# A change to a kernel

A Trainium2 kernel in Tile for eight cores. Each change is traced through the code before it is run; then its result is given, and at the end why.

## The inputs

From the reference program:

~~~python
kernel_name = 'mk_conv_preact_d1_conv_nchw512_483e7f'
_drawn_inputs = setup_float32
def setup_float32(seed: int = 0):
    np.random.seed(seed)
    _w = jnp.asarray
    def _rec_inputs():
        import jax
        import jax.numpy as jnp
        _gk = jax.random.key(0)
        x = -0.0006322 + 1.001 * jax.random.normal(jax.random.fold_in(_gk, 1), (2, 512, 53, 53), jnp.float32)
        return x
    x = _rec_inputs()
    def _L0_conv_setup():
        import jax, jax.numpy as jnp
        import numpy as np
        B, C, H, W = (2, 512, 53, 53)
        N_HEADS = 8
        D_HEAD = C // N_HEADS
        key = jax.random.key(0)
        k1, k2, k3, k4 = jax.random.split(key, 4)
        scale = D_HEAD ** (-0.5)
        return {'x': jax.random.normal(k1, (B, C, H, W), dtype=jnp.float32), 'w_in': jax.random.normal(k2, (3 * C, C), dtype=jnp.float32) * 0.02, 'pos_h': jax.random.normal(k3, (H, D_HEAD), dtype=jnp.float32) * scale, 'pos_w': jax.random.normal(k4, (W, D_HEAD), dtype=jnp.float32) * scale}
    _L0_conv_all = _L0_conv_setup()
    _L0_conv_in = {k: v for k, v in _L0_conv_all.items() if k in ('w_in', 'pos_h', 'pos_w', )}
    del _L0_conv_all
    return {
        "x": x,
        "L0_conv_w_in": _L0_conv_in["w_in"],
        "L0_conv_pos_h": _L0_conv_in["pos_h"],
        "L0_conv_pos_w": _L0_conv_in["pos_w"],
    }
def setup_float32(seed=0):
    import zlib
    import numpy as np
    out = dict(_drawn_inputs(seed))
    spreads = {}
    factors = {'L0_conv_pos_h': 8.0, 'L0_conv_pos_w': 8.0}
    for name, (base, spread) in spreads.items():
        noise = np.random.default_rng([zlib.crc32(name.encode()), seed]).standard_normal(out[name].shape)
        drawn = base * np.exp(spread * noise) if base else spread * noise
        out[name] = jnp.asarray(drawn.astype(out[name].dtype))
    for name, factor in factors.items():
        out[name] = (out[name] * factor).astype(out[name].dtype)
    return out
def setup_inputs():
    return {k: jnp.asarray(v).astype(jnp.bfloat16) for k, v in setup_float32(0).items()}
~~~

## The kernel

This version passes the check below.

~~~python
import concourse.bass as bass
from concourse import mybir
FP32 = mybir.dt.float32
BF16 = mybir.dt.bfloat16
ALU = mybir.AluOpType
ACTF = mybir.ActivationFunctionType
ET = mybir.EngineType
HW = 2809
HWP = 2816
NJ = 22
IB = [(0, 512), (512, 512), (1024, 512), (1536, 512), (2048, 505), (2553, 256)]
CH = [(0, 512), (512, 512), (1024, 512), (1536, 512), (2048, 512), (2560, 256)]
SHIFT = 44.0
DV = 1864
WARM = 6
def input_shard_spec():
    return {"x": ("core_a", None, None, None)}
def kernel(tc, ins, outs):
    nc = tc.nc
    x, w_in, pos_h, pos_w = ins["x"], ins["L0_conv_w_in"], ins["L0_conv_pos_h"], ins["L0_conv_pos_w"]
    out = outs[0]
    pid = nc.partition_id()
    xv = x[:, :, :, :].rearrange("b (t p) h w -> p (b t) (h w)", p=128)
    outv = out[:, :, :, :].rearrange("b (t p) h w -> p (b t) (h w)", p=128)
    hp = pid % 4
    with (
        tc.tile_pool(name="const", bufs=1) as cp,
        tc.tile_pool(name="big", bufs=1) as big,
        tc.tile_pool(name="ptile", bufs=31) as pp,
        tc.tile_pool(name="psum_s", bufs=12) as sp,
        tc.tile_pool(name="fin", bufs=1) as fin,
        tc.tile_pool(name="pss", bufs=2, space=bass.MemoryType.PSUM) as pss,
        tc.tile_pool(name="psb", bufs=1, space=bass.MemoryType.PSUM) as psb,
    ):
        evs = [big.tile([128, 8, n], BF16, name=f"ev{k}") for k, (_, n) in enumerate(IB)]
        r2 = cp.tile([128, 8, 2], FP32, name="r2")
        xt = big.tile([128, 4, HWP], BF16, name="xt")
        xo = big.tile([128, HW], BF16, name="xo")
        wrs = [pp.tile([128, 2, 512], BF16, name="P") for _ in range(2)]
        wr = [wrs[0][:, 0, :], wrs[0][:, 1, :], wrs[1][:, 0, :]]
        ph = cp.tile([53, 2, 64], BF16, name="ph")
        pw = cp.tile([53, 2, 64], BF16, name="pw")
        ident = cp.tile([128, 128], BF16, name="ident")
        gB = cp.tile([128, 128], FP32, name="gB")
        epst = cp.tile([128, 1], FP32, name="epst")
        vaug = big.tile([128, NJ, 2, 64], BF16, name="vaug")
        ones = cp.tile([128, 2, 64], BF16, name="ones")
        wT = big.tile([128, 4, 384], BF16, name="wT")
        wS = big.tile([128, 4, 384], BF16, name="wS")
        embT = big.tile([128, HWP], FP32, name="embT")
        phT = cp.tile([128, 53], FP32, name="phT")
        pwT = cp.tile([128, 53], FP32, name="pwT")
        qT = big.tile([128, HWP], BF16, name="qT")
        kT = big.tile([128, HWP], BF16, name="kT")
        bqv = cp.tile([128, 2], FP32, name="bqv")
        scr = pp.tile([128, 2, 512], BF16, name="P")[:].rearrange("p a b -> p (a b)")
        def B(i, shape, dt, name):
            return psb.tile(shape, dt, name=name, tag=f"b{i}")
        with tc.collective(replica_groups=[list(range(8))], shared_outs=[e[:] for e in evs] + [r2[:]], sems=7) as cc, \
                tc.manual_schedule(engines={ET.PE, ET.DVE, ET.Activation, ET.Pool}):
            nc.scalar.preload_act_table_set("natural_log_exp_and_others")
            nc.scalar.dma_start(out=ph[:], in_=pos_h[:, :].unsqueeze(1).broadcast_to([53, 2, 64]))
            nc.scalar.dma_start(out=pw[:], in_=pos_w[:, :].unsqueeze(1).broadcast_to([53, 2, 64]))
            nc.sync.dma_start(out=xo[:, 0:DV], in_=xv[:, bass.ds(hp, 1), 0:DV])
            nc.sync.dma_start(out=xo[:, DV:HW], in_=xv[:, bass.ds(hp, 1), DV:HW])
            for g in (1, 0, 2):
                nc.sync.dma_start(out=wr[g], in_=w_in[bass.ds(hp * 128 + g * 512, 128), :])
            nc.sync.dma_start(out=xt[:, :, 0:512], in_=xv[:, :, 0:512])
            nc.vector.memset(ident[:], 1.0)
            nc.vector.memset(gB[:], DV / (16.0 * HW))
            nc.vector.memset(epst[:], 1e-5)
            nc.vector.memset(ones[:], 1.0)
            nc.vector.memset(embT[:, HW:HWP], 0.0)
            nc.gpsimd.affine_select(out=ident[:], in_=ident[:], compare_op=ALU.is_equal, fill=0.0, base=0,
                                    pattern=[[-1, 128]], channel_multiplier=1)
            gBv = gB[:].rearrange("p (a b) -> p a b", b=16)
            nc.gpsimd.affine_select(out=gBv, in_=gBv, compare_op=ALU.is_ge, fill=0.0, base=0,
                                    pattern=[[-16, 8], [0, 16]], channel_multiplier=1)
            nc.gpsimd.affine_select(out=gBv, in_=gBv, compare_op=ALU.is_ge, fill=0.0, base=15,
                                    pattern=[[16, 8], [0, 16]], channel_multiplier=-1)
            nc.gpsimd.affine_select(out=ones[:, 1, :], in_=ones[:, 1, :], compare_op=ALU.is_ge, fill=0.0,
                                    base=HW - 128 * (NJ - 1) - 1, pattern=[[0, 64]], channel_multiplier=-1)
            for i, (src, dst) in enumerate(((ph, phT), (pw, pwT))):
                pt2 = B(i, [128, 1024], BF16, "ptp")
                nc.tensor.transpose(pt2[:, 0:53], src[:].rearrange("p a b -> p (a b)"), ident[0:53, 0:53])
                nc.scalar.activation(dst[:], pt2[:, 0:53], ACTF.Copy, scale=0.125)
            def emb_rows(r0, rn):
                nc.gpsimd.tensor_tensor(
                    out=embT[:, r0 * 53:(r0 + rn) * 53].rearrange("p (a b) -> p a b", b=53),
                    in0=phT[:, r0:r0 + rn].unsqueeze(2).broadcast_to([128, rn, 53]),
                    in1=pwT[:].unsqueeze(1).broadcast_to([128, rn, 53]), op=ALU.add)
            emb_rows(0, 10)
            emb_rows(10, 22)
            bst = cp.tile([128, 4, 6], FP32, name="bst")
            mv = cp.tile([128, 2], FP32, name="mv")
            asum = cp.tile([128, 2], FP32, name="asum")
            gst = cp.tile([128, 2], FP32, name="gst")
            mr = cp.tile([128, 2], FP32, name="mr")
            nv = cp.tile([128, 1], FP32, name="nv")
            rm = cp.tile([128, 4, 2], FP32, name="rm")
            mb = cp.tile([128, 4], BF16, name="mb")
            q4 = DV // 4
            for ci in range(4):
                nc.vector.bn_stats(bst[:, ci, :], xo[:, ci * q4:(ci + 1) * q4])
            nc.scalar.activation(scr[:, 0:HW - DV], xo[:, DV:HW], ACTF.Identity, scale=1.0 / DV, accum_out=asum[:, 0:1])
            nc.scalar.activation(scr[:, 0:HW - DV], xo[:, DV:HW], ACTF.Square, scale=DV ** -0.5, accum_out=asum[:, 1:2])
            nc.vector.bn_aggr(mv[:], bst[:].rearrange("p a b -> p (a b)"))
            nc.vector.scalar_tensor_tensor(out=mv[:, 1:2], in0=mv[:, 0:1], scalar=mv[:, 0:1], in1=mv[:, 1:2],
                                           op0=ALU.mult, op1=ALU.add)
            wtp = []
            for g in (1, 0, 2):
                pt = B(g, [128, 2, 4, 128], BF16, "wtp")
                for t in range(4):
                    nc.tensor.transpose(pt[:, 0, t, :], wr[g][:, t * 128:(t + 1) * 128], ident[:])
                wtp.append((g, pt))
            gp = B(3, [128, 512], FP32, "gp")
            nc.tensor.matmul(gp[:, 0:2], lhsT=gB[:], rhs=mv[:], start=True, stop=False)
            nc.tensor.matmul(gp[:, 0:2], lhsT=gB[:], rhs=asum[:], start=False, stop=True)
            nc.vector.tensor_copy(gst[:], gp[:, 0:2])
            nc.vector.scalar_tensor_tensor(out=nv[:], in0=gst[:, 0:1], scalar=gst[:, 0:1], in1=gst[:, 1:2],
                                           op0=ALU.mult, op1=ALU.subtract)
            nc.scalar.activation(nv[:], nv[:], ACTF.Ln, scale=-1.0, bias=epst[:])
            nc.scalar.activation(mr[:, 1:2], nv[:], ACTF.Exp, scale=-0.5)
            nc.vector.tensor_copy(mr[:, 0:1], gst[:, 0:1])
            for c0, cn in ((512, 1024), (1536, HW - 1536)):
                nc.vector.tensor_copy(xt[:, 0, c0:c0 + 1], gst[:, 0:1])
                nc.sync.dma_start(out=xt[:, :, c0:c0 + cn], in_=xv[:, :, c0:c0 + cn])
            inc = cc.remote_dma_broadcast_einops(r2[:], mr[:], remote_sem=cc.sems[6], repeat="R p f -> S p R f")
            cc.wait_inc(cc.sems[6], inc, acquire=[r2[:]])
            for g, pt in wtp:
                nc.vector.tensor_copy(wT[:, :, g * 128:(g + 1) * 128], pt[:, 0, :, :])
            wu = pss.tile([128, 2, 512], FP32, name="S")
            for _ in range(WARM):
                nc.tensor.matmul(wu[:, 0, :], lhsT=ident[:], rhs=xt[:, 0, 0:512], start=True, stop=True)
            nc.gpsimd.tensor_copy(rm[:], r2[:, bass.ds((pid // 4) * 4, 4), :])
            emb_rows(32, 21)
            nc.gpsimd.memset(xt[:, :, HW:HWP], 0.0)
            for t in range(4):
                if t == 3:
                    nc.scalar.activation(wS[:, t, 0:256], wT[:, t, 0:256], ACTF.Copy, scale=rm[:, t, 1:2])
                else:
                    nc.vector.tensor_scalar(wS[:, t, 0:256], wT[:, t, 0:256], rm[:, t, 1:2], None, op0=ALU.mult)
            nc.vector.tensor_scalar(mb[:], rm[:, :, 0], -1.0, None, op0=ALU.mult)
            nc.scalar.activation(wS[:, 3, 256:384], wT[:, 3, 256:384], ACTF.Copy, scale=rm[:, 3, 1:2])
            def mm_q(qp, c0, cn):
                for t in range(4):
                    nc.tensor.matmul(qp, lhsT=wS[:, t, 0:128], rhs=xt[:, t, c0:c0 + cn], start=(t == 0), stop=(t == 3))
            def mm_k(kp, c0, cn):
                for t in range(4):
                    nc.tensor.matmul(kp, lhsT=wS[:, t, 128:256], rhs=xt[:, t, c0:c0 + cn], start=(t == 0), stop=(t == 3))
            def ev_k(kp, c0, cn):
                nc.vector.scalar_tensor_tensor(out=kT[:, c0:c0 + cn], in0=kp, scalar=8.0, in1=embT[:, c0:c0 + cn],
                                               op0=ALU.mult, op1=ALU.add)
            def bias(bp, col, w0):
                for t in range(4):
                    nc.tensor.matmul(bp[:, 0:1], lhsT=wS[:, t, w0:w0 + 128], rhs=mb[:, t:t + 1], start=(t == 0), stop=(t == 3))
                nc.vector.tensor_copy(bqv[:, col:col + 1], bp[:, 0:1])
            def halves(w0, c, b, evac):
                c0, cn = CH[c]
                p = [None]
                def half(t0):
                    if t0 == 0:
                        p[0] = B(b() if callable(b) else b, [128, 512], FP32, "pj")
                    for t in (t0, t0 + 1):
                        nc.tensor.matmul(p[0][:, 0:cn], lhsT=wS[:, t, w0:w0 + 128], rhs=xt[:, t, c0:c0 + cn],
                                         start=(t == 0), stop=(t == 3))
                    did(0.53 * cn / 512, 1)
                    if t0:
                        evac(p[0][:, 0:cn], c0, cn)
                        dve(0.64, tm["pe"])
                return [lambda: half(0), lambda: half(2)]
            def ev_q(qp, c0, cn):
                nc.vector.tensor_scalar(qT[:, c0:c0 + cn], qp, bqv[:, 0:1], None, op0=ALU.add)
            vtile = {}
            def t_v(j):
                c, jj = divmod(j, 4)
                if jj == 0:
                    vtile[c] = B(free_bank(), [128, 4, 128], FP32, "vp")
                vp = vtile[c]
                for t in range(4):
                    nc.tensor.matmul(vp[:, jj, :], lhsT=xt[:, t, j * 128:(j + 1) * 128], rhs=wS[:, t, 256:384],
                                     start=(t == 0), stop=(t == 3))
                did(0.27, 1)
                if jj == 3 or j == NJ - 1:
                    n = jj + 1
                    nc.vector.tensor_copy(vaug[:, c * 4:c * 4 + n, :, :],
                                          vp[:, 0:n, :].rearrange("p a (h d) -> p a h d", h=2))
                    vready[c] = dve(0.6, tm["pe"])
            steps = []
            for k, (i0, n) in enumerate(IB):
                per = 2 if n == 256 else 1
                for j0 in range(0, NJ, per):
                    steps.append((k, j0, per))
            nst = len(steps)
            def paired(s):
                k, j0, per = steps[s]
                return (j0 // per) % 2 == 1 and j0 < NJ - 2 - (4 if k == len(IB) - 1 else 0)
            def covered(s):
                return paired(s) or (s + 1 < nst and steps[s + 1][0] == steps[s][0] and paired(s + 1))
            Pt, St, acc, lac = {}, {}, {}, {}
            def emit_S(s):
                k, j0, per = steps[s]
                i0, n = IB[k]
                S = pss.tile([128, 2, 512], FP32, name="S")
                for jj in range(per):
                    j = j0 + jj
                    for c in range(2):
                        for h in range(2):
                            o = slice(64 * h, 64 * h + 64)
                            nc.tensor.matmul(S[64 * c:64 * c + 64, h, jj * n:jj * n + n],
                                             lhsT=kT[o, j * 128 + 64 * c:j * 128 + 64 * c + 64],
                                             rhs=qT[o, i0:i0 + n], start=True, stop=True)
                P = pp.tile([128, 2, 512], BF16, name="P")
                nc.scalar.activation(P[:, :, 0:per * n], S[:, :, 0:per * n], ACTF.Exp, bias=-SHIFT)
                Pt[s] = P
            def emit_sum(s):
                k, j0, per = steps[s]
                m = IB[k][1] * per
                t = sp.tile([128, 2, 512], BF16, name="ps")
                nc.vector.tensor_tensor(out=t[:, :, 0:m], in0=Pt[s - 1][:, :, 0:m], in1=Pt[s][:, :, 0:m], op=ALU.add)
                St[s] = t
            def emit_av(s):
                k, j0, per = steps[s]
                n = IB[k][1]
                if j0 == 0:
                    acc[k] = [B(r, [128, 512], FP32, "acc") for r in range(2)]
                for jj in range(per):
                    j = j0 + jj
                    if k == len(IB) - 1:
                        for h in range(2):
                            nc.tensor.matmul(acc[k][0][64 * h:64 * h + 64, 0:n], lhsT=vaug[:, j, h, :],
                                             rhs=Pt[s][:, h, jj * n:jj * n + n], start=(j == 0), stop=(j == NJ - 1))
                        continue
                    for r in range(2):
                        rr = slice(64 * r, 64 * r + 64)
                        for h in range(2):
                            nc.tensor.matmul(acc[k][r][64 * h:64 * h + 64, 0:n], lhsT=vaug[rr, j, h, :],
                                             rhs=Pt[s][rr, h, jj * n:jj * n + n], start=(j == 0), stop=(j == NJ - 1))
            def emit_l(s):
                k, j0, per = steps[s]
                n = IB[k][1]
                single = not paired(s)
                src = Pt[s] if single else St[s]
                if k not in lac:
                    lac[k] = [B(2 + r, [128, 512], FP32, "lac") for r in range(2)]
                    first = True
                else:
                    first = False
                for u in range(per):
                    end = single and j0 + u == NJ - 1
                    if k == len(IB) - 1:
                        for h in range(2):
                            nc.tensor.matmul(lac[k][0][64 * h:64 * h + 64, 0:n], lhsT=ones[:, 1 if end else 0, :],
                                             rhs=src[:, h, u * n:u * n + n], start=(first and u == 0), stop=end)
                        continue
                    for r in range(2):
                        rr = slice(64 * r, 64 * r + 64)
                        for h in range(2):
                            nc.tensor.matmul(lac[k][r][64 * h:64 * h + 64, 0:n], lhsT=ones[rr, 1 if end else 0, :],
                                             rhs=src[rr, h, u * n:u * n + n], start=(first and u == 0), stop=end)
            fo, fl = {}, {}
            def join(dst, two, k):
                n = IB[k][1]
                t = fin.tile([128, 512], FP32, name=dst, bufs=2)
                yield 0.6, lambda: nc.vector.tensor_copy(t[:, 0:n], two[0][:, 0:n])
                yield 0.6, lambda: nc.vector.tensor_tensor(out=t[:, 0:n], in0=two[1][:, 0:n], in1=t[:, 0:n], op=ALU.add)
                (fo if dst == "o" else fl)[k] = t
            def fin_tasks(k):
                i0, n = IB[k]
                lastb = k == len(IB) - 1
                oin, ls = fo[k], fl[k]
                o = fin.tile([128, 512], FP32, name="o", bufs=2) if lastb else oin
                rc = fin.tile([128, 512], FP32, name="ls", bufs=2) if lastb else ls
                res = fin.tile([128, 512], BF16, name="res", bufs=2)
                def rec(a, b):
                    nc.vector.reciprocal(rc[:, a:b], ls[:, a:b])
                def mul():
                    nc.vector.tensor_tensor(out=o[:, 0:n], in0=oin[:, 0:n], in1=rc[:, 0:n], op=ALU.mult)
                def send():
                    nc.vector.scalar_tensor_tensor(out=res[:, 0:n], in0=o[:, 0:n], scalar=bqv[:, 1:2], in1=xo[:, i0:i0 + n],
                                                   op0=ALU.add, op1=ALU.add)
                    ev = evs[k]
                    inc = cc.remote_dma_broadcast_einops(ev[:], res[:, 0:n], remote_sem=cc.sems[k], repeat="R p f -> S p R f")
                    cc.wait_inc(cc.sems[k], inc, acquire=[ev[:]])
                    nc.sync.dma_start(out=outv[:, :, i0:i0 + n], in_=ev[:])
                if lastb:
                    def rec_last():
                        nc.scalar.activation(rc[:, 0:n], ls[:, 0:n], ACTF.Ln)
                        nc.scalar.activation(rc[:, 0:n], rc[:, 0:n], ACTF.Exp, scale=-1.0)
                    return [(0.0, rec_last), (0.35, mul), (0.35, send)]
                t = [(0.45, lambda a=a: rec(a, min(a + 64, n))) for a in range(0, n, 64)]
                return t + [(0.6, mul), (0.6, send)]
            kp = B(0, [128, 512], FP32, "kp")
            mm_k(kp[:, 0:256], 0, 256)
            ev_k(kp[:, 0:256], 0, 256)
            bias(B(3, [128, 512], FP32, "bp"), 0, 0)
            qp = B(1, [128, 512], FP32, "qp")
            mm_q(qp[:, 0:512], 0, 512)
            nc.scalar.activation(qT[:, 256:512], qp[:, 256:512], ACTF.Identity, bias=bqv[:, 0:1])
            nc.vector.tensor_scalar(qT[:, 0:256], qp[:, 0:256], bqv[:, 0:1], None, op0=ALU.add)
            kp = B(2, [128, 512], FP32, "kp")
            mm_k(kp[:, 0:256], 256, 256)
            emit_S(0)
            ev_k(kp[:, 0:256], 256, 256)
            emit_S(1)
            for t in range(3):
                nc.vector.tensor_scalar(wS[:, t, 256:384], wT[:, t, 256:384], rm[:, t, 1:2], None, op0=ALU.mult)
            SC, EX = 0.265, 0.904
            tm = {"pe": 0.0, "dve": 0.0, "mode": 0}
            te = {0: EX, 1: 2 * EX}
            vready = {}
            bq = [3, 0, 1, 2]
            cnt = [0]
            def free_bank():
                cnt[0] += 1
                return bq[(cnt[0] - 1) % 4]
            def did(cost, mode=0):
                tm["pe"] += cost + (0.106 if mode != tm["mode"] else 0.0)
                tm["mode"] = mode
            def dve(cost, after):
                tm["dve"] = max(tm["dve"], after + 0.15) + cost
                return tm["dve"] + 0.15
            def t_b():
                bias(B(free_bank(), [128, 512], FP32, "bp"), 1, 256)
                did(0.12, 1)
            proj = []
            def add(deadline, cost, fns):
                for i, fn in enumerate(fns):
                    proj.append((deadline + i, cost, fn))
            for c in range(1, 6):
                add(4 * c - 2.9, 0.55 * CH[c][1] / 512, halves(128, c, free_bank, ev_k))
            for j in range(NJ):
                add(20 + 0.25 * j, 0.27, [lambda j=j: t_v(j)])
            add(18, 0.55, halves(0, 1, free_bank, ev_q))
            add(26, 0.12, [t_b])
            proj.sort(key=lambda t: t[0])
            late = []
            avq, lq, finq = [], [], []
            lready = {}
            nav, nl = {}, {}
            for s2, (k, j0, per) in enumerate(steps):
                avq.append(s2)
                nav[k] = nav.get(k, 0) + 1
                if paired(s2) or not covered(s2):
                    lq.append(s2)
                    nl[k] = nl.get(k, 0) + 1
            avq.reverse()
            lq.reverse()
            afree = [0.0]
            lfree = [0.0]
            def done(k, cntr, free, dst, two):
                cntr[k] -= 1
                if cntr[k]:
                    return
                if k == len(IB) - 1:
                    (fo if dst == "o" else fl)[k] = two[0]
                else:
                    for c, fn in list(join(dst, two, k)):
                        fn()
                        free[0] = dve(c, tm["pe"])
                if free is afree and k + 2 < len(IB):
                    for fn in halves(0, k + 2, 0, ev_q):
                        late.append((22 * (k + 2) - 4, free[0], fn))
                if nav[k] == 0 and nl[k] == 0:
                    finq.extend(fin_tasks(k))
            def run_late():
                late.pop(0)[2]()
                if not late:
                    afree[0] = tm["dve"] + 0.15
            def acost(s2):
                k, j0, per = steps[s2]
                return 0.265 * per * IB[k][1] / 512
            def try_av(force=False):
                if not avq:
                    return None
                s2 = avq[-1]
                k, j0, per = steps[s2]
                if s2 not in te:
                    return None
                if not force and te[s2] + 0.15 > tm["pe"]:
                    return None
                if any(j // 4 not in vready for j in range(j0, j0 + per)):
                    return None
                if not force and ((k == 0 and vready[j0 // 4] > tm["pe"]) or (j0 == 0 and afree[0] > tm["pe"])):
                    return None
                if j0 == 0 and (proj or late):
                    return None
                return s2
            def try_l(force=False):
                if not lq:
                    return None
                s2 = lq[-1]
                if s2 not in te:
                    return None
                k = steps[s2][0]
                if k not in lac and (proj or (not force and lfree[0] > tm["pe"])):
                    return None
                r = lready.get(s2) if paired(s2) else te[s2] + 0.15
                if r is None or (not force and r > tm["pe"]):
                    return None
                return s2
            def run_av():
                s2 = avq.pop()
                emit_av(s2)
                k = steps[s2][0]
                did(acost(s2), 2 if k == len(IB) - 1 else 0)
                done(k, nav, afree, "o", acc[k])
            def run_l():
                s2 = lq.pop()
                emit_l(s2)
                k = steps[s2][0]
                did(acost(s2), 2 if k == len(IB) - 1 else 0)
                done(k, nl, lfree, "ls", lac[k])
            def sums(s):
                if s >= 0 and paired(s):
                    emit_sum(s)
                    lready[s] = dve(0.61, te[s])
            def fill(limit, s):
                while True:
                    a, l = try_av(), try_l()
                    if late and late[0][1] <= tm["pe"]:
                        if tm["pe"] + 0.74 > limit:
                            return
                        run_late()
                        continue
                    if proj:
                        if tm["pe"] + proj[0][1] + (0.1 if tm["mode"] else 0.2) > limit:
                            return
                        proj.pop(0)[2]()
                        continue
                    if a is None and l is None:
                        return
                    if l is not None and (a is None or l <= a):
                        if tm["pe"] + acost(l) > limit:
                            return
                        run_l()
                    else:
                        if tm["pe"] + acost(a) > limit:
                            return
                        run_av()
            for s in range(2, nst):
                sums(s - 2)
                npop = 0
                while finq and npop < 3 and tm["dve"] < te[s - 2] + 0.6:
                    c, fn = finq.pop(0)
                    fn()
                    tm["dve"] = max(tm["dve"], tm["pe"]) + c
                    npop += 1
                while proj and proj[0][0] <= s:
                    proj.pop(0)[2]()
                while late and late[0][0] <= s:
                    run_late()
                while avq and avq[-1] <= s - 29:
                    while late:
                        run_late()
                    if try_av(True) is None:
                        run_l()
                    else:
                        run_av()
                fill(te[s - 1] - SC - 0.25, s)
                emit_S(s)
                k, j0, per = steps[s]
                tm["pe"] = max(tm["pe"], te[s - 2] + 0.12)
                did(SC)
                te[s] = max(te[s - 1], tm["pe"] + 0.22) + 0.05 + 0.8333e-3 * 2 * per * IB[k][1]
            sums(nst - 2)
            sums(nst - 1)
            while finq:
                finq.pop(0)[1]()
            while avq or lq:
                a, l = try_av(True), try_l(True)
                if l is not None and (a is None or l <= a):
                    run_l()
                else:
                    run_av()
            while finq:
                finq.pop(0)[1]()
~~~

## The check

Each version is built for the chip and then run in the instruction-level simulator with its race detector on. The run must end, and the outputs must be finite and agree with the reference within bounds. A version can fail by a data race, a semaphore race, a deadlock, NaN or inf, wrong values, a read of memory that it has not written, or a refusal by the build. The simulator fills memory that was never written with NaN and refuses most reads of bytes that still belong to an earlier tile. Tile gives a tile its slot at its first write; tiles of one tag take their slots in the order in which the code first writes them, while other ready work may be reordered; a deadlock over slots is found when the kernel is built.

## Change 1, to the kernel above

~~~diff
--- before.py
+++ after.py
@@ -175,7 +175,7 @@
             def t_v(j):
                 c, jj = divmod(j, 4)
                 if jj == 0:
-                    vtile[c] = B(free_bank(), [128, 4, 128], FP32, "vp")
+                    vtile[c] = B(free_hi(), [128, 4, 128], FP32, "vp")
                 vp = vtile[c]
                 for t in range(4):
                     nc.tensor.matmul(vp[:, jj, :], lhsT=xt[:, t, j * 128:(j + 1) * 128], rhs=wS[:, t, 256:384],
@@ -263,7 +263,7 @@
                 n = IB[k][1]
                 t = fin.tile([128, 512], FP32, name=dst, bufs=2)
                 yield 0.6, lambda: nc.vector.tensor_copy(t[:, 0:n], two[0][:, 0:n])
-                yield 0.6, lambda: nc.vector.tensor_tensor(out=t[:, 0:n], in0=two[1][:, 0:n], in1=t[:, 0:n], op=ALU.add)
+                yield 0.85, lambda: nc.vector.tensor_tensor(out=t[:, 0:n], in0=two[1][:, 0:n], in1=t[:, 0:n], op=ALU.add)
                 (fo if dst == "o" else fl)[k] = t
             def fin_tasks(k):
                 i0, n = IB[k]
@@ -283,8 +283,9 @@
                     inc = cc.remote_dma_broadcast_einops(ev[:], res[:, 0:n], remote_sem=cc.sems[k], repeat="R p f -> S p R f")
                     cc.wait_inc(cc.sems[k], inc, acquire=[ev[:]])
                     nc.sync.dma_start(out=outv[:, :, i0:i0 + n], in_=ev[:])
-                if lastb:
+                if k >= len(IB) - 2:
                     def rec_last():
+                        te[max(te)] += 0.0 if lastb else 1.05
                         nc.scalar.activation(rc[:, 0:n], ls[:, 0:n], ACTF.Ln)
                         nc.scalar.activation(rc[:, 0:n], rc[:, 0:n], ACTF.Exp, scale=-1.0)
                     return [(0.0, rec_last), (0.35, mul), (0.35, send)]
@@ -314,6 +315,9 @@
             def free_bank():
                 cnt[0] += 1
                 return bq[(cnt[0] - 1) % 4]
+            def free_hi():
+                cnt[0] += 1
+                return 2 + cnt[0] % 2
             def did(cost, mode=0):
                 tm["pe"] += cost + (0.106 if mode != tm["mode"] else 0.0)
                 tm["mode"] = mode
@@ -321,7 +325,7 @@
                 tm["dve"] = max(tm["dve"], after + 0.15) + cost
                 return tm["dve"] + 0.15
             def t_b():
-                bias(B(free_bank(), [128, 512], FP32, "bp"), 1, 256)
+                bias(B(free_hi(), [128, 512], FP32, "bp"), 1, 256)
                 did(0.12, 1)
             proj = []
             def add(deadline, cost, fns):
@@ -330,9 +334,10 @@
             for c in range(1, 6):
                 add(4 * c - 2.9, 0.55 * CH[c][1] / 512, halves(128, c, free_bank, ev_k))
             for j in range(NJ):
-                add(20 + 0.25 * j, 0.27, [lambda j=j: t_v(j)])
+                add(28.5 + 0.45 * j, 0.27, [lambda j=j: t_v(j)])
             add(18, 0.55, halves(0, 1, free_bank, ev_q))
-            add(26, 0.12, [t_b])
+            add(39.5, 0.55, halves(0, 2, free_hi, ev_q))
+            add(42, 0.12, [t_b])
             proj.sort(key=lambda t: t[0])
             late = []
             avq, lq, finq = [], [], []
@@ -358,9 +363,9 @@
                     for c, fn in list(join(dst, two, k)):
                         fn()
                         free[0] = dve(c, tm["pe"])
-                if free is afree and k + 2 < len(IB):
-                    for fn in halves(0, k + 2, 0, ev_q):
-                        late.append((22 * (k + 2) - 4, free[0], fn))
+                if free is afree and k + 3 < len(IB):
+                    for fn in halves(0, k + 3, 0, ev_q):
+                        late.append((22 * (k + 3) - 5, free[0], fn))
                 if nav[k] == 0 and nl[k] == 0:
                     finq.extend(fin_tasks(k))
             def run_late():
@@ -383,7 +388,7 @@
                     return None
                 if not force and ((k == 0 and vready[j0 // 4] > tm["pe"]) or (j0 == 0 and afree[0] > tm["pe"])):
                     return None
-                if j0 == 0 and (proj or late):
+                if j0 == 0 and (late or (proj and proj[0][0] < 28)):
                     return None
                 return s2
             def try_l(force=False):
@@ -453,10 +458,9 @@
                 while avq and avq[-1] <= s - 29:
                     while late:
                         run_late()
-                    if try_av(True) is None:
-                        run_l()
-                    else:
-                        run_av()
+                    while try_av(True) is None:
+                        proj.pop(0)[2]()
+                    run_av()
                 fill(te[s - 1] - SC - 0.25, s)
                 emit_S(s)
                 k, j0, per = steps[s]
~~~

### Trace

**Step 1. The hunks, in order.**
- `t_v` takes the `vp` PSUM tile from `free_hi()` (tags b2, b3) instead of any of b0 to b3.
- `join`: a modelled DVE cost goes from 0.6 to 0.85.
- `fin_tasks`: block 4 also uses `rec_last` (Ln, Exp on ACT) and adds 1.05 to the last `te`.
- `free_hi` is new; it shares `cnt`.
- `t_b` takes its bank from `free_hi`.
- V deadlines become 28.5 + 0.45j. q chunk 2 joins `proj` at 39.5, and `t_b` moves to 42.
- `done` queues chunk k+3 instead of k+2.
- `try_av` may open `acc` while `proj` holds entries with deadline 28 or more.
- The forced loop pops `proj` until an AV is possible; its `run_l()` is gone.

**Step 2. Banks of the projections.**
`proj` sorts as k1 to k5 halves (1.1 to 18.1), q1 (18, 19), V0 to V21 (28.5 to 37.95), q2 (39.5, 40.5), bias (42). `free_bank` serves only k1 to k5 and q1, all below 28: banks 3, 0, 1, 2, 3, 0, which brings `cnt` to 6. `free_hi` then gives V tiles c = 0 to 5 the banks 3, 2, 3, 2, 3, 2, q2 bank 3 and the bias bank 2. When `acc` opens on banks 0 and 1, entries left in `proj` touch only 2 and 3. No clash follows for `acc`.

**Step 3. `lac` and `proj`.**
`lac` uses `B(2 + r, ...)`, banks 2 and 3. `try_l` still says `if k not in lac and (proj or ...): return None`. So no `emit_l` of block 0 is issued before `proj` is empty. Bank sharing is therefore safe, but the first `l` moves later along with `proj`. What does `l` release? It reads `St[s]`, tiles "ps" of `psum_s`, `bufs=12`. Does the thirteenth sum come before the first `l`?

**Step 4. When the thirteenth sum is issued.**
`paired(s)` holds for odd j0 < 20. Block 0 gives steps 1, 3, ..., 19: ten sums. Block 1 starts at step 22: steps 23, 25, 27 are the sums 11, 12, 13. `sums(s - 2)` issues step 27 at the top of s = 29. The question is whether `proj` is empty by the end of s = 28.

**Step 5. Hand run of the PE model, first trips.**
Start: pe = 0, te0 = 0.904, te1 = 1.808. Each step allows work up to te[s-1] − 0.515, and te grows by 0.903.
- s = 2: k1 half 0 by deadline, pe 0.636. Then 0.636 + 0.65 = 1.286 against 1.293, so k1 half 1 goes, pe 1.166. emit_S brings 1.537; te2 = 2.711.
- s = 3: 1.537 + 0.75 = 2.287 against 2.196, nothing. pe 2.193, te3 = 3.615.
- s = 4: k2 half 0, pe 3.202. s = 5: 3.952 against 4.003, k2 half 1, pe 4.209. s = 6: 4.959 against 4.906, nothing.

The pattern is two halves per three steps: k3 at 7 and 8, k4 at 10 and 11, nothing at 9 and 12.

**Step 6. Middle trips.**
At s = 13, pe = 10.323 and te12 = 11.745: k5 half 0 fits, then q1 does not. s = 14: q1 half 0. s = 15: k5 half 1. s = 16: q1 half 1, pe 14.146, te16 = 15.358.
- s = 17: V0; V1 would need 14.892 against 14.843.
- s = 18: V1, V2 (15.692 against 15.746).
- s = 19: V3. s = 20: V4, V5.

So one and two V tasks alternate. No V deadline (28.5 on) forces more. s = 21 to 28 add V6 to V17. After s = 28, V18 to V21, both q2 halves and the bias remain. `fill` returns at `if proj:` whenever the next task does not fit, so no AV and no `l` has been issued. The shortfall is about six tasks, well beyond rounding in this model.

**Step 7. What stands at s = 29.**
`emit_sum(27)` is issued first. It is the thirteenth first write under tag "ps" with twelve slots, so it needs the slot of `St[1]`, whose reader is `emit_l(1)`. That has not been issued, because `proj` is not empty. The old V deadlines ended at 25.25 and the bias at 26, so `lac` could open before step 29 there; this explains why 12 was enough.

**Step 8. Is late issue of `l(1)` harmless?**
DVE and PE are both in `manual_schedule(engines={ET.PE, ET.DVE, ...})`, so each is taken to keep code order. On DVE, behind the thirteenth sum, come the V evacuations `nc.vector.tensor_copy(vaug[...])` for c = 4 (j 16 to 19) and c = 5, then `ev_q` of q2 and the bias copy to `bqv`. On PE, `emit_l(1)` writes `lac` in banks 2 and 3, last held by the bias tile (bank 2) and q2 (bank 3). Those slots release only after their DVE evacuations.
The circle is: sum 13 waits for `l(1)`; `l(1)` waits for the bias and q2 evacuations; these sit behind sum 13 on DVE. Popping the rest of `proj` inside the forced loop at s = 29 would not help, since that loop runs after `sums(s - 2)`.

**Step 9. The forced loop itself.**
At s = 29 `avq[-1]` = 0 ≤ 0. `try_av(True)`: proj[0][0] = 28.5 + 0.45·18 = 36.6, above 28, and `vready[0]` exists, so AV 0 runs. With `proj` empty every `vready` exists, so `proj.pop(0)` does not meet an empty list. This frees P slots but no "ps" slot.

**Step 10. Remaining places.**
q chunk 2 is written by the `halves(0, 2, ...)` entry, and chunks 3, 4, 5 come from blocks 0, 1, 2 through `late`; block 5 (from 2553) needs chunks 4 and 5, both covered. The bias column 1 of `bqv` is written before any `send`. `rec_last` for block 4 works in place on `fl[4]`, an SBUF fp32 tile, which ACT may read and write. `bqv[:, 0:1]` for the new `ev_q` was written at the start. `te[max(te)]` exists, as `te` holds keys from the start. None of these adds a fault.

**Step 11. Weighing.**
The slot circle of step 8 follows from the code's own cost model, with a margin of several tasks, and does not depend on timing at run time. It would be found when the kernel is built, before any value is computed. The only reservation is the reading of `manual_schedule` as code order on DVE. The forecast is a deadlock over the twelve "ps" slots.

Verdict before the run: it deadlocks (chance of passing: 6 in 100).

### Result

The version deadlocked.

~~~text
concourse.bass_interp.DeadlockException: Deadlock detected!
Tile ps_620 (needed by I-621, InstTensorTensor from kernel.py::220) is waiting for a slot of tag 'ps' (without tag= or offset=, a tile's tag is its name) of pool 'psum_s' (bufs=12); all of that tag's slots are held by ps_299, ps_318, ps_337, ps_359, ps_378, ps_400, ps_422, ps_446, ps_475, ps_504, ps_562, ps_591.
Tile pj_770 (needed by I-771, InstMatmult from kernel.py::165) is waiting for a slot of tag 'b3' of pool 'psb' (bufs=1); all of that tag's slots are held by vp_593.
If the tiles on a line above must be live at the same time, raise bufs= for their tag or give some of them another tag.
Core 0, ins I-632, InstTensorCopy from kernel.py::186 deadlocked waiting for instruction I-621, InstTensorTensor from kernel.py::220 to start in instruction I-632
Core 0, ins I-652, InstTensorTensor from kernel.py::220 deadlocked waiting for instruction I-632, InstTensorCopy from kernel.py::186 to start in instruction I-652
Core 0, ins I-652, InstTensorTensor from kernel.py::220 deadlocked waiting for instruction I-621, InstTensorTensor from kernel.py::220 to start in instruction I-652
Core 0, ins I-677, InstTensorCopy from kernel.py::186 deadlocked waiting for instruction I-652, InstTensorTensor from kernel.py::220 to start in instruction I-677
Core 0, ins I-686, InstTensorTensor from kernel.py::220 deadlocked waiting for instruction I-652, InstTensorTensor from kernel.py::220 to start in instruction I-686
Core 0, ins I-686, InstTensorTensor from kernel.py::220 deadlocked waiting for instruction I-677, InstTensorCopy from kernel.py::186 to start in instruction I-686
Core 0, ins I-772, InstMatmult from kernel.py::165 deadlocked waiting for
~~~

## Trying a fix

Step 8 found this. I-621 at line 220 is the thirteenth sum; ps_620 finds all 12 slots of tag 'ps' held. PE needs b3 for pj_770, still held by vp_593, while the copy I-632 waits behind I-621. Before a thirteenth live sum, `sums` must empty `proj` and issue the oldest `l`.

~~~diff
--- before.py
+++ after.py
@@ -419,4 +419,8 @@
             def sums(s):
                 if s >= 0 and paired(s):
+                    while sum(1 for u in lq if u < s and paired(u)) >= 12:
+                        while proj:
+                            proj.pop(0)[2]()
+                        run_l()
                     emit_sum(s)
                     lready[s] = dve(0.61, te[s])
~~~

V, q2 and bias evacuations now precede `l(1)`, and `l(1)` precedes sum 27, so the circle is gone and unread sums never exceed 12. P tiles peak at 29 in the AV window plus two unpaired ones waiting for `l`, which is exactly 31. Space and banks are unchanged. The remaining risks are that tight count and a later fault that the build stop hid, for instance over the "o" and "ls" slots. Chance of passing: 88 in 100.

The patched version passed the check.

The run confirms that the guard before `emit_sum` removes the circle and that no second fault follows; it was not run on a chip. It cures the fault. By the printed cost model it gives up the postponement past s = 29: what is left in `proj` goes out there in one burst, before the forced loop, so the relaxed `try_av` gate opens nothing earlier. That gate stays unproven.

## Why change 1 failed

The check states that a tile takes a slot at its first write. The messages show DVE keeping code order under `manual_schedule`: the copy I-632 waits for I-621 to start. So when all slots of a tag are held, the last reader of at least one of them must not depend on anything behind the write that wants a slot. Before the change V deadlines ended at 25.25 and the bias at 26, so `proj` was empty by s = 26, before sum 13.

On a chip. The build stops while the instructions are being ordered, so no program exists and nothing reaches a chip.

The trace in hindsight. The forecast was right. Step 7 decided it, by counting the thirteenth "ps" write while no `emit_l` had been issued; step 8 closed the circle through banks 2 and 3.

Step 5 is false in "nothing at 9 and 12": at s = 12 the next task is k5 half 0, whose cost is 0.275, and 9.629 + 0.475 = 10.104 fits under 10.326. Step 6 therefore starts s = 13 from pe = 10.323 where the model gives 10.429, and places k5 half 0 and every later task one step too late: V0 goes at s = 16, and V18 is done by the end of s = 28. What remains is V19 to V21, two q2 halves and the bias, which is six tasks; the trace's own list, from V18, has seven. The name vp_593 bears this out, since it comes directly after the twelfth sum, so V16 opens at s = 27 and not at 28. In step 9 the head of `proj` is then V19, with deadline 37.05 and not 36.6. None of this touches the conclusion.

The result settles step 11's reservation about DVE order. Step 10's reading that the other places are sound was not tested by the first run; the patched version, which keeps those lines, passed the check.

To carry over. When a change postpones work that gates the first consumer of a multi-slot tag, count the producer's writes up to the moment that gate opens and compare with `bufs`. Then check whether the gated work needs an evacuation queued behind the write that lacks a slot.
